# A change to a kernel

A Trainium2 kernel in Tile. Each change is traced through the code before it is run; then its result is given, and at the end why.

## The inputs

The reference program's inputs, by name, type and shape:

~~~text
x: float32 [6250, 128]
src: int32 [100000]
dst: int32 [100000]
edge_attr_64: float32 [100000, 64]
edge_weight1: float32 [100000, 1]
L0_gnn_W_w: float32 [128, 128]
L0_gnn_W_b: float32 [128]
L0_gnn_a_w: float32 [256, 1]
L0_gnn_a_b: float32 [1]
L1_gnn_u: float32 [64, 64]
L1_gnn_W1a: float32 [192, 128]
L1_gnn_b1a: float32 [128]
L1_gnn_W1b: float32 [128, 128]
L1_gnn_b1b: float32 [128]
L1_gnn_W2a: float32 [320, 128]
L1_gnn_b2a: float32 [128]
L1_gnn_W2b: float32 [128, 128]
L1_gnn_b2b: float32 [128]
L2_gnn_Wl1: float32 [128, 256]
L2_gnn_bl1: float32 [256]
L2_gnn_Wr1: float32 [128, 256]
L2_gnn_br1: float32 [256]
L2_gnn_We1: float32 [1, 256]
L2_gnn_att1: float32 [4, 64]
L2_gnn_cb1: float32 [256]
L2_gnn_bng1: float32 [256]
L2_gnn_bnb1: float32 [256]
L2_gnn_pa: float32 []
L2_gnn_Wl2: float32 [256, 128]
L2_gnn_bl2: float32 [128]
L2_gnn_Wr2: float32 [256, 128]
L2_gnn_br2: float32 [128]
L2_gnn_We2: float32 [1, 128]
L2_gnn_att2: float32 [1, 128]
L2_gnn_cb2: float32 [128]
L2_gnn_bng2: float32 [128]
L2_gnn_bnb2: float32 [128]
L2_gnn_skipW: float32 [128, 128]
L2_gnn_skipb: float32 [128]
L3_gnn_W1_in: float32 [256, 128]
L3_gnn_b1_in: float32 [128]
L3_gnn_W2_in: float32 [128, 128]
L3_gnn_b2_in: float32 [128]
L3_gnn_W1_hid: float32 [256, 128]
L3_gnn_b1_hid: float32 [128]
L3_gnn_W2_hid: float32 [128, 128]
L3_gnn_b2_hid: float32 [128]
L3_gnn_W1_out: float32 [256, 128]
L3_gnn_b1_out: float32 [128]
L3_gnn_W2_out: float32 [128, 128]
L3_gnn_b2_out: float32 [128]
~~~

## The kernel

This version passes the check below. Parts that the changes do not touch are left out, as marked.

~~~python
from contextlib import ExitStack
import concourse.bass as bass
import concourse.tile as tile
from concourse import mybir
from concourse._compat import with_exitstack
from concourse.masks import make_identity
F32 = mybir.dt.float32
BF = mybir.dt.bfloat16
I32 = mybir.dt.int32
AF = mybir.ActivationFunctionType
OP = mybir.AluOpType
AX = mybir.AxisListType
PSUM = bass.MemoryType.PSUM
DRAM = bass.MemoryType.DRAM
P = 128
N = 6250
NT = 49
NP = NT * P
# ... lines 19 to 24 stand in the diff
D = 128
HEADS = 4
# ... lines 27 to 39 stand in the diff
        return t
    def column(pool, src, n, name):
        t = pool.tile([n, 1], F32, name=name)
        nc.sync.dma_start(t, bass.AP(tensor=src.tensor, offset=src.offset, ap=[[1, n], [1, 1]]))
        return t
    def gather(dst, table, idx):
        nc.gpsimd.indirect_dma_start(
            out=dst, out_offset=None, in_=table,
            in_offset=bass.IndirectOffsetOnAxis(ap=idx, axis=0),
# ... lines 49 to 66 stand in the diff
    endS = const.tile([P, NT], I32, name="endS")
    endD = const.tile([P, NT], I32, name="endD")
    hasS = const.tile([P, NT], F32, name="hasS")
# ... lines 70 to 77 stand in the diff
            xs = x[:, 7 * g:7 * g + 7, :]
            mean = work.tile([P, 7], F32, name="mean")
            V.tensor_reduce(mean, xs, AX.X, OP.add)
            V.tensor_scalar(mean, mean, 1.0 / D, None, op0=OP.mult)
            xc = work.tile([P, 7, D], F32, name="xc")
            V.tensor_tensor(xc, xs, mean[:, :, None].to_broadcast([P, 7, D]), OP.subtract)
            sq = work.tile([P, 7, D], F32, name="sq")
            S.activation(sq, xc, AF.Square)
            var = work.tile([P, 7], F32, name="var")
            V.tensor_reduce(var, sq, AX.X, OP.add)
            V.tensor_scalar(var, var, 1.0 / D, LN_EPS, op0=OP.mult, op1=OP.add)
            S.activation(var, var, AF.Sqrt)
            V.reciprocal(var, var)
            V.scalar_tensor_tensor(h[:, 7 * g:7 * g + 7, :], xc, 0.0,
                                   var[:, :, None].to_broadcast([P, 7, D]),
                                   op0=OP.max, op1=OP.mult)
        return h
    def transposed(pool, psum, h, blocks=1):
        hT = pool.tile([P, blocks, NP], F32, name="hT")
        for b in range(blocks):
            for i0 in range(0, NT, 4):
                n = min(4, NT - i0)
                pt = psum.tile([P, 4, P], F32, name="pt")
                for j in range(n):
                    nc.tensor.transpose(pt[:, j, :], h[:, i0 + j, b * P:(b + 1) * P], ident)
                S.copy(hT[:, b, i0 * P:(i0 + n) * P], pt[:, :n, :].rearrange("f j n -> f (j n)"))
        return hT
    def project(work, psum, hT, w, bias, width, tables, blocks=1, keep=None):
        for i in range(NT):
            pp = psum.tile([P, 512], F32, name="pp")
            for b in range(blocks):
                nc.tensor.matmul(pp[:, :width], hT[:, b, i * P:(i + 1) * P], w[:, b, :],
                                 start=b == 0, stop=b == blocks - 1)
            if keep is None:
                ev = work.tile([P, width], F32, name="ev")
            else:
                ev = keep[:, i, :]
            V.tensor_tensor(ev, pp[:, :width], bias, OP.add)
            for t, c0, n in tables:
                nc.sync.dma_start(t[i * P:(i + 1) * P, :], ev[:, c0:c0 + n])
    def mask_tile(pool, src, s, name):
        t = pool.tile([P, SUP * 512], BF, name=name)
        nc.sync.dma_start(t, bass.AP(tensor=src.tensor, offset=src.offset + s * SUP * 512,
                                     ap=[[0, P], [1, SUP * 512]]))
        return t
    def rows_of(t, ch):
        return t.rearrange("(ch p c) f -> ch p (c f)", p=P, c=4)[ch]
    def store_rows(work, psum, sc, dst, ch):
        pb = psum.tile([P, 4, P], F32, name="pb")
        for c in range(4):
            nc.tensor.transpose(pb[:, c, :], slots(sc)[:, c, :], ident)
        row = work.tile([P, 4, P], F32, name="row")
        S.copy(row, pb)
        nc.sync.dma_start(rows_of(dst, ch), row.rearrange("p c f -> p (c f)"))
    with ExitStack() as st:
        srt = st.enter_context(tc.tile_pool(name="srt", bufs=1))
        T0 = dram.tile([NP, D], F32, name="T0")
        s_tab = srt.tile([P, NT], F32, name="s_tab")
        d_tab = srt.tile([P, NT], F32, name="d_tab")
        with ExitStack() as sn:
            big = sn.enter_context(tc.tile_pool(name="n0", bufs=1))
            work = sn.enter_context(tc.tile_pool(name="n0w", bufs=2))
            psum = sn.enter_context(tc.tile_pool(name="n0p", bufs=2, space=PSUM))
# ... lines 141 to 143 left out
            asrc = bcast_row(big, a["L0_gnn_a_w"][0:D, :], D, "asrc")
            adst = bcast_row(big, a["L0_gnn_a_w"][D:2 * D, :], D, "adst")
            h = ln_relu(big, work)
            hT = transposed(big, psum, h)
            project(work, psum, hT, w0, b0, D, [(T0, 0, D)], keep=h)
            for tab, row in ((s_tab, asrc), (d_tab, adst)):
                for g in range(NT // 7):
                    pr = work.tile([P, 7, D], F32, name="pr")
                    V.tensor_tensor(pr, h[:, 7 * g:7 * g + 7, :],
                                    row[:, None, :].to_broadcast([P, 7, D]), OP.mult)
                    V.tensor_reduce(tab[:, 7 * g:7 * g + 7], pr, AX.X, OP.add)
        src_i = srt.tile([P, TC], I32, name="src_i")
        dst_i = srt.tile([P, TC], I32, name="dst_i")
        wgt = srt.tile([P, TC], F32, name="wgt")
        nc.sync.dma_start(src_i, a["src"].rearrange("(p t) -> p t", t=TC))
        nc.sync.dma_start(dst_i, a["dst"].rearrange("(p t) -> p t", t=TC))
        nc.sync.dma_start(wgt, a["edge_weight1"].rearrange("(p t) o -> p (t o)", t=TC))
        tri_l = srt.tile([P, P], F32, name="tri_l")
        V.tensor_scalar(tri_l, iof, pid, None, op0=OP.is_lt)
        tri_u = srt.tile([P, P], F32, name="tri_u")
        V.tensor_scalar(tri_u, iof, pid, None, op0=OP.is_gt)
        recS = srt.tile([P, TC, 4], I32, name="recS")
        recD = srt.tile([P, TC, 4], I32, name="recD")
        posS = srt.tile([P, TC], I32, name="posS")
        posD = srt.tile([P, TC], I32, name="posD")
        posE = srt.tile([P, TC], I32, name="posE")
        e_s = srt.tile([P, TC], F32, name="e_s")
# ... lines 171 to 177 stand in the diff
                in_=src, in_offset=None,
            )
            tc.declare_no_dep(ins.ins, group=group, reason="each edge has a row of its own")
            tc.add_to_no_dep_group(group, ins.ins)
            members.append(ins)
        def after_all(ins, members):
            info = mybir.DependencyInfo(mybir.DependencyClass.Sync, mybir.DependencyReason.DATA)
            for m in members:
                tc.add_manual_dep(ins.ins, m.ins.name, info, reason="reads the scattered rows")
        def counting_sort(name, key_i, tab, e_out, pos, end, has, rcnt, each):
            with ExitStack() as ss:
                one = ss.enter_context(tc.tile_pool(name=f"so{name}", bufs=1))
                w = ss.enter_context(tc.tile_pool(name=f"sw{name}", bufs=3))
                hp = ss.enter_context(tc.tile_pool(name=f"sh{name}", bufs=8))
                ps = ss.enter_context(tc.tile_pool(name=f"sp{name}", bufs=1, space=PSUM))
                kf = one.tile([P, TC], F32, name="kf")
                lo = one.tile([P, TC], F32, name="lo")
                hi = one.tile([P, TC], F32, name="hi")
                ti = one.tile([P, TC], I32, name="ti")
                tj = one.tile([P, TC], I32, name="tj")
                V.tensor_copy(kf, key_i)
                V.tensor_scalar(ti, key_i, P - 1, None, op0=OP.bitwise_and)
                V.tensor_copy(lo, ti)
                V.tensor_scalar(tj, key_i, 7, None, op0=OP.logical_shift_right)
                V.tensor_copy(hi, tj)
                def onehots(t, n):
# ... lines 204 to 207 left out
                    oh = w.tile([P, n, NT], BF, name=f"oh{n}")
# ... lines 209 to 212 left out
                ph = ps.tile([P, NT], F32, name="ph")
                for g in range(TC // 8):
                    ol, oh = onehots(8 * g, 8)
# ... lines 216 to 231 left out
                last = one.tile([P, NT], F32, name="last")
# ... lines 233 to 241 left out
                for g in range(TC // 4):
                    t = 4 * g
                    ol, oh = onehots(t, 4)
# ... lines 245 to 252 left out
                    V.tensor_scalar(olt, lr, pid, None, op0=OP.is_equal)
                    same = w.tile([P, 4], F32, name="same")
                    for j in range(4):
                        scr = w.tile([P, P], BF, name="scr")
                        V.scalar_tensor_tensor(scr, kr[:, j, :], kf[:, t + j:t + j + 1], tri_l,
                                               op0=OP.is_equal, op1=OP.mult,
                                               accum_out=same[:, j:j + 1])
                    pd = ps.tile([P, 4, NT], F32, name="pd")
                    for j in range(4):
                        nc.tensor.matmul(pd[:, j, :], ol[:, j, :], oh[:, j, :], start=True,
                                         stop=True)
                    pe = ps.tile([P, 2, 4, NT], F32, name="pe")
# ... lines 265 to 267 left out
                        nc.tensor.matmul(pe[:, 0, j, :], olt[:, j, :], before, start=True,
                                         stop=True)
                        nxt = hp.tile([P, NT], F32, name="nxt")
                        V.tensor_tensor(nxt, before, pd[:, j, :], OP.add)
                        before = nxt
                    sel = w.tile([P, 2, 4, NT], F32, name="sel")
                    V.tensor_tensor(sel, pe, oh[:, None, :, :].to_broadcast([P, 2, 4, NT]), OP.mult)
                    got = w.tile([P, 2, 4], F32, name="got")
                    V.tensor_reduce(got, sel, AX.X, OP.add)
                    V.scalar_tensor_tensor(pos[:, t:t + 4], got[:, 0, :], 1.0, same, op0=OP.add,
                                           op1=OP.add)
# ... lines 279 to 288 stand in the diff
        cur = {}
        def move_dst(t):
            if t % 8 == 0:
                cur["ea"] = ea_pool.tile([P, 8, 64], F32, name="ea")
                nc.sync.dma_start(cur["ea"], ea_in[:, t:t + 8, :])
            V.tensor_scalar(posE[:, t:t + 4], posD[:, t:t + 4], -1.0, None, op0=OP.add)
# ... lines 295 to 301 stand in the diff
            ab = bcast_row(one, a["L0_gnn_a_b"], 1, "ab")
            e = one.tile([P, TC], F32, name="e")
            V.scalar_tensor_tensor(e, e_s, ab, e_d, op0=OP.add, op1=OP.add)
            V.scalar_tensor_tensor(e, e, 0.01, e, op0=OP.mult, op1=OP.max)
            pad = one.tile([P, TC], F32, name="pad")
            V.tensor_scalar(pad, src_i, float(N), -BIG, op0=OP.is_ge, op1=OP.mult)
            V.tensor_tensor(e, e, pad, OP.add)
            mx = one.tile([P, 1], F32, name="mx")
            V.tensor_reduce(mx, e, AX.X, OP.max)
            allmx = one.tile([P, 1], F32, name="allmx")
            nc.gpsimd.partition_all_reduce(allmx, mx, P, bass.bass_isa.ReduceOp.max)
            nmx = one.tile([P, 1], F32, name="nmx")
            V.tensor_scalar(nmx, allmx, -1.0, None, op0=OP.mult)
            sm = one.tile([P, 1], F32, name="sm")
            S.activation(e, e, AF.Exp, bias=nmx, scale=1.0, accum_out=sm)
            allsm = one.tile([P, 1], F32, name="allsm")
            nc.gpsimd.partition_all_reduce(allsm, sm, P, bass.bass_isa.ReduceOp.add)
            V.reciprocal(allsm, allsm)
            V.tensor_copy(recS[:, :, 0], src_i)
            V.tensor_copy(recS[:, :, 1], dst_i)
            V.tensor_scalar(recS[:, :, 2].bitcast(F32), e, allsm, None, op0=OP.mult)
            V.memset(recS[:, :, 3], 0)
        for t in range(TC):
            scatter(R4S, posS[:, t:t + 1], recS[:, t, :], "R4S", mem_s)
# ... lines 326 to 333 stand in the diff
                for k in range(2):
                    t = one.tile([P, TC, 4], I32, name=f"keys{k}")
                    ins = nc.sync.dma_start(
                        t.rearrange("p t w -> p (t w)"),
                        bass.AP(tensor=R.tensor, offset=R.offset + 4 * k,
                                ap=[[TC * 4, P], [1, TC * 4]]))
                    after_all(ins, mem)
                    halves.append(t)
                keep = one.tile([P, TC], BF, name="keep")
                V.tensor_tensor(keep, halves[0][:, :, 0], halves[1][:, :, 0], OP.is_equal)
                nc.sync.dma_start(keep_d.rearrange("(p t) -> p t", t=TC), keep)
                if neg_d is not None:
                    neg = one.tile([P, TC], BF, name="neg")
                    V.tensor_scalar(neg, keep, -1.0, BIG, op0=OP.add, op1=OP.mult)
                    nc.sync.dma_start(neg_d.rearrange("(p t) -> p t", t=TC), neg)
    def load_records(t, R, mem):
        ins = nc.sync.dma_start(
            t.rearrange("p (ch c) w -> p ch (c w)", c=4),
# ... lines 352 to 358 stand in the diff
        return resD[:, 4 * ch + c, 0:1]
    A0 = dram.tile([EP, D], F32, name="A0")
    with ExitStack() as st:
        one = st.enter_context(tc.tile_pool(name="l0", bufs=1))
        w = st.enter_context(tc.tile_pool(name="l0w", bufs=3))
        gp = st.enter_context(tc.tile_pool(name="l0g", bufs=6))
        ps = st.enter_context(tc.tile_pool(name="l0p", bufs=2, space=PSUM))
        resS = one.tile([P, CH * 4, 4], I32, name="resS")
        load_records(resS, R4S, mem_s)
        att = resS.bitcast(F32)
        prev = None
        for ch in range(CH):
            if ch % SUP == 0:
                mk = mask_tile(w, keepS_d, ch // SUP, "mk")
            g = gp.tile([P, 4, D], F32, name="g")
            for c in range(4):
                gather(g[:, c, :], T0, resS[:, 4 * ch + c, 1:2])
            V.tensor_tensor(g, g, att[:, 4 * ch:4 * ch + 4, 2:3].to_broadcast([P, 4, D]), OP.mult)
            pt = ps.tile([P, 4, P], F32, name="pt")
            for c in range(4):
                nc.tensor.transpose(pt[:, c, :], g[:, c, :], ident)
            z = w.tile([P, 512], F32, name="z")
            S.copy(slots(z), pt)
            sc = w.tile([P, 512], F32, name="sc")
            k0 = (ch % SUP) * 512
            V.tensor_tensor_scan(sc, mk[:, k0:k0 + 512], z,
                                 0.0 if prev is None else prev[:, 511:512], OP.mult, OP.add)
            prev = sc
            store_rows(w, ps, sc, A0, ch)
        for i in range(NT):
            g = gp.tile([P, D], F32, name="gn")
# ... lines 390 to 394 left out
    with ExitStack() as st:
        one = st.enter_context(tc.tile_pool(name="l1", bufs=1))
# ... lines 397 to 400 left out
        wb = one.tile([P, D], F32, name="wb")
# ... lines 402 to 413 left out
        with ExitStack() as sn:
            work = sn.enter_context(tc.tile_pool(name="l1n", bufs=2))
            psum = sn.enter_context(tc.tile_pool(name="l1q", bufs=2, space=PSUM))
            h = ln_relu(work, work)
            hT = transposed(one, psum, h)
            project(work, psum, hT, wa, b1a, D, [(T1, 0, D)])
        with ExitStack() as se:
            w = se.enter_context(tc.tile_pool(name="l1w", bufs=3))
            gp = se.enter_context(tc.tile_pool(name="l1g", bufs=6))
            ps = se.enter_context(tc.tile_pool(name="l1p", bufs=2, space=PSUM))
            prev = None
            for ch in range(CH):
                if ch % SUP == 0:
                    mk = mask_tile(w, keepD_d, ch // SUP, "mk")
# ... lines 428 to 438 left out
                pz = ps.tile([P, 4, P], F32, name="pz")
# ... lines 440 to 445 left out
                sc = w.tile([P, 512], F32, name="sc")
                k0 = (ch % SUP) * 512
                V.tensor_tensor_scan(sc, mk[:, k0:k0 + 512], z,
                                     0.0 if prev is None else prev[:, 511:512], OP.mult, OP.add)
                prev = sc
                store_rows(w, ps, sc, A1, ch)
        with ExitStack() as sn:
            w = sn.enter_context(tc.tile_pool(name="l1m", bufs=4))
            ps = sn.enter_context(tc.tile_pool(name="l1r", bufs=2, space=PSUM))
            pu = ps.tile([P, 512], F32, name="py")
            nc.tensor.matmul(pu[:, 0:1], w2u, u0, start=True, stop=True)
            cst = one.tile([P, 1], F32, name="cst")
            V.tensor_tensor(cst, pu[:, 0:1], b2a, OP.add)
            for i in range(NT):
# ... lines 460 to 473 left out
                pz = ps.tile([P, P], F32, name="pz")
# ... lines 475 to 479 left out
                py = ps.tile([P, 512], F32, name="py")
# ... lines 481 to 513 left out
    def attention_pass(name, TL, TR, we, att, heads, dst, width):
        blocks = 2 if heads > 1 else 1
        F = blocks * P
        with ExitStack() as se:
            one = se.enter_context(tc.tile_pool(name=f"{name}o", bufs=1))
            w = se.enter_context(tc.tile_pool(name=f"{name}w", bufs=2))
            gp = se.enter_context(tc.tile_pool(name=f"{name}g", bufs=3))
            ps = se.enter_context(tc.tile_pool(name=f"{name}p", bufs=2, space=PSUM))
# ... lines 522 to 524 left out
            if heads > 1:
# ... lines 526 to 529 left out
                for b in range(blocks):
                    col = column(one, att[2 * b:2 * b + 2, :], P, f"col{b}")
                    for k in range(2):
                        hd = 2 * b + k
                        rows = slice(64 * k, 64 * k + 64)
# ... lines 535 to 540 left out
            else:
                col = column(one, att, P, "col")
# ... lines 543 to 548 left out
            for ch in range(CH):
                if ch % SUP == 0:
                    mk = mask_tile(w, negD_d, ch // SUP, "mk")
                neg = mk[:, (ch % SUP) * 512:(ch % SUP) * 512 + 512]
# ... lines 553 to 566 left out
                    px = ps.tile([P, 4, P], F32, name="pt")
# ... lines 568 to 570 left out
                    pq = ps.tile([P, 4, P], F32, name="pt")
# ... lines 572 to 598 left out
                row = w.tile([P, 4, width], F32, name="row")
                for b in range(blocks):
                    if heads > 1:
                        rb = ps.tile([P, 512], F32, name="ps")
                        pb = ps.tile([P, 512], F32, name="ps")
                        nc.tensor.matmul(pb, sel[:, b, :], p, start=True, stop=True)
                        nc.tensor.matmul(rb, sel[:, b, :], r, start=True, stop=True)
                    else:
                        rb, pb = r, p
# ... lines 608 to 613 left out
                    pk = ps.tile([P, 4, P], F32, name="pb")
# ... lines 615 to 617 left out
                pk = ps.tile([P, 4, P], F32, name="pb")
# ... lines 619 to 644 left out
    with ExitStack() as sn:
        big = sn.enter_context(tc.tile_pool(name="l2n", bufs=1))
        work = sn.enter_context(tc.tile_pool(name="l2m", bufs=2))
        psum = sn.enter_context(tc.tile_pool(name="l2q", bufs=2, space=PSUM))
# ... lines 649 to 652 left out
        for k, nm in ((0, "L2_gnn_bl1"), (1, "L2_gnn_br1")):
# ... lines 654 to 660 left out
        hT = transposed(big, psum, h)
        project(work, psum, hT, wlr, blr, 2 * F1, [(TL1, 0, F1), (TR1, F1, F1)])
        for i in range(NT):
            pp = psum.tile([P, 512], F32, name="pp")
# ... lines 665 to 669 left out
    with ExitStack() as sn:
        big = sn.enter_context(tc.tile_pool(name="l3n", bufs=1))
        work = sn.enter_context(tc.tile_pool(name="l3m", bufs=2))
        psum = sn.enter_context(tc.tile_pool(name="l3q", bufs=2, space=PSUM))
# ... lines 674 to 676 left out
        pa = bcast_row(big, a["L2_gnn_pa"], 1, "pa")
# ... lines 678 to 681 left out
        for k, nm in ((0, "L2_gnn_bl2"), (1, "L2_gnn_br2")):
            nc.sync.dma_start(blr[:, k * D:(k + 1) * D],
                              bass.AP(tensor=a[nm].tensor, offset=a[nm].offset,
                                      ap=[[0, P], [1, D]]))
        y = big.tile([P, NT, F1], F32, name="y")
        attention_nodes(work, A2A, W2A, F1, HEADS, cb, y)
        batch_norm_prelu(work, psum, y, F1, bg, bb, pa)
        yT = transposed(big, psum, y, blocks=2)
        project(work, psum, yT, wlr, blr, 2 * D, [(TL2, 0, D), (TR2, D, D)], blocks=2)
    attention_pass("gb", TL2, TR2, a["L2_gnn_We2"], a["L2_gnn_att2"], 1, A2B, W2B)
    with ExitStack() as sn:
        big = sn.enter_context(tc.tile_pool(name="l4n", bufs=1))
        work = sn.enter_context(tc.tile_pool(name="l4m", bufs=2))
        psum = sn.enter_context(tc.tile_pool(name="l4q", bufs=2, space=PSUM))
        cb = bcast_row(big, a["L2_gnn_cb2"], D, "cb")
        bg = bcast_row(big, a["L2_gnn_bng2"], D, "bg")
        bb = bcast_row(big, a["L2_gnn_bnb2"], D, "bb")
        pa = bcast_row(big, a["L2_gnn_pa"], 1, "pa")
        y = big.tile([P, NT, D], F32, name="y")
        attention_nodes(work, A2B, W2B, D, 1, cb, y)
        batch_norm_prelu(work, psum, y, D, bg, bb, pa)
# ... lines 703 to 773 stand in the diff
    out = np.full((rows, *v.shape[1:]), fill, v.dtype)
    out[:len(v)] = v
    return out
def kernel(**inputs):
    import numpy as np
    import concourse.bacc as bacc
    from concourse.bass_utils import run_bass_kernel_spmd
    nc = bacc.Bacc("TRN2", target_bir_lowering=False, num_devices=1)
    arrays, args = {}, {}
    for name, v in inputs.items():
        v = np.asarray(v)
        if name == "x":
            v = _padded(v, NP, 0)
        elif name in _EDGES:
            v = _padded(v, EP, _EDGES[name])
# ... lines 789 to 793 left out
    with tile.TileContext(nc) as tc:
# ... lines 795 to 797 left out
~~~

## The check

Each version is built for the chip and then run in the instruction-level simulator with its race detector on. The run must end, and the outputs must be finite and agree with the reference within bounds. A version can fail by a data race, a semaphore race, a deadlock, NaN or inf, wrong values, a read of memory that it has not written, or a refusal by the build. The simulator fills memory that was never written with NaN and refuses most reads of bytes that still belong to an earlier tile. Tile gives a tile its slot at its first write; tiles of one tag take their slots in the order in which the code first writes them, while other ready work may be reordered; a deadlock over slots is found when the kernel is built. The race detector takes semaphore waits and drains, with what follows from them, as order. Queue order serves between TensorE's matmuls and transposes, except in the row-tile case below; on another engine it does not order a compute instruction's write after an earlier compute instruction's read, whatever the distance. It also counts as data races, when nothing orders them, two engines on one PSUM bank and 32-partition quadrant, reads included; two matmuls from different row tiles of one tiling mode into one bank and quadrant; and two Pool instructions in which different Q7 cores both read or both write the same 16 partitions, the cores being counted from each operand's start partition. A wait on an engine's compute instruction covers its earlier compute instructions. Most reads of SBUF or PSUM bytes last written under another tensor's name are refused, padding included.

## Change 1, to the kernel above

~~~diff
--- before.py
+++ after.py
@@ -19,6 +19,7 @@
 TAIL = N - (NT - 1) * P
 E = 100000
 TC = 784
+TR = 782
 EP = TC * P
 CH = EP // 512
 SUP = 4
@@ -27,13 +28,110 @@
 BIG = 3.0e38
 LN_EPS = 1e-5
 BN_EPS = 1e-5
+WIN = 128
+def window(k):
+    return min(max(32 * k - 64, 0), NP - WIN)
 @with_exitstack
 def tile_gnn_stack(ctx: ExitStack, tc: tile.TileContext, a: dict, out: bass.AP):
     nc = tc.nc
     V = nc.vector
+    const = ctx.enter_context(tc.tile_pool(name="shared", bufs=1))
+    ident = const.tile([P, P], F32, name="ident")
+    make_identity(nc, ident)
+    iof = const.tile([P, P], F32, name="iof")
+    nc.gpsimd.iota(iof, pattern=[[1, P]], base=0, channel_multiplier=0,
+                   allow_small_or_imprecise_dtypes=True)
+    pid = const.tile([P, 1], F32, name="pid")
+    nc.gpsimd.iota(pid, pattern=[[0, 1]], base=0, channel_multiplier=1,
+                   allow_small_or_imprecise_dtypes=True)
+    ones = const.tile([P, P], F32, name="ones")
+    V.memset(ones, 1.0)
+    ones_tail = const.tile([P, P], F32, name="ones_tail")
+    V.tensor_scalar(ones_tail, pid.to_broadcast([P, P]), float(TAIL), None, op0=OP.is_lt)
+    srcE = const.tile([P, TC], I32, name="srcE")
+    endE = const.tile([P, TC], F32, name="endE")
+    sh = dict(ident=ident, iof=iof, pid=pid, ones=ones, ones_tail=ones_tail, srcE=srcE, endE=endE)
+    dram = ctx.enter_context(tc.tile_pool(name="shared_d", bufs=1, space=DRAM))
+    for nm in ("dw_d", "neg_d", "keep_d"):
+        sh[nm] = dram.tile([256 + EP], BF, name=nm)
+    R = EP // 1024
+    flag = const.tile([P, 1], I32, name="flag")
+    with ExitStack() as st:
+        one = st.enter_context(tc.tile_pool(name="pre", bufs=1))
+        ps = st.enter_context(tc.tile_pool(name="prep", bufs=2, space=PSUM))
+        d_i = one.tile([R, 1024], I32, name="d_i")
+        nc.sync.dma_start(d_i, a["dst"].rearrange("(r j) -> r j", j=1024))
+        s_i = one.tile([R, 1024], I32, name="s_i")
+        nc.scalar.dma_start(s_i, a["src"].rearrange("(r j) -> r j", j=1024))
+        edge_i = one.tile([R, 2], I32, name="edge_i")
+        V.memset(edge_i[:, 0:1], -1)
+        V.memset(edge_i[:, 1:2], 1 << 20)
+        dcol = bass.AP(tensor=a["dst"].tensor, offset=a["dst"].offset + 1023,
+                       ap=[[1024, R - 1], [1, 1]])
+        nc.sync.dma_start(edge_i[1:R, 0:1], dcol)
+        dcol = bass.AP(tensor=a["dst"].tensor, offset=a["dst"].offset + 1024,
+                       ap=[[1024, R - 1], [1, 1]])
+        nc.sync.dma_start(edge_i[0:R - 1, 1:2], dcol)
+        dx = one.tile([R, 1026], F32, name="dx")
+        V.tensor_copy(dx[:, 1:1025], d_i)
+        V.tensor_copy(dx[:, 0:1], edge_i[:, 0:1])
+        V.tensor_copy(dx[:, 1025:1026], edge_i[:, 1:2])
+        wb = one.tile([R, 3], F32, name="wb")
+        nc.gpsimd.iota(wb, pattern=[[32, 3]], base=-64, channel_multiplier=64,
+                       allow_small_or_imprecise_dtypes=True)
+        V.tensor_scalar(wb, wb, 0.0, float(NP - WIN), op0=OP.max, op1=OP.min)
+        dw = one.tile([R, 1024], F32, name="dw")
+        for j, (lo, hi) in enumerate(((0, 256), (256, 768), (768, 1024))):
+            V.tensor_scalar(dw[:, lo:hi], dx[:, 1 + lo:1 + hi], wb[:, j:j + 1], None,
+                            op0=OP.subtract)
+        step = one.tile([R, 1025], F32, name="step")
+        V.tensor_tensor(step, dx[:, 1:1026], dx[:, 0:1025], OP.subtract)
+        ext = one.tile([R, 3], F32, name="ext")
+        V.tensor_reduce(ext[:, 0:1], step, AX.X, OP.min)
+        V.tensor_reduce(ext[:, 1:2], dw, AX.X, OP.min)
+        V.tensor_reduce(ext[:, 2:3], dw, AX.X, OP.max)
+        V.tensor_scalar(ext[:, 0:2], ext[:, 0:2], 0.0, None, op0=OP.is_lt)
+        V.tensor_scalar(ext[:, 2:3], ext[:, 2:3], float(WIN - 1), None, op0=OP.is_gt)
+        bad = one.tile([R, 1], F32, name="bad")
+        V.tensor_reduce(bad, ext, AX.X, OP.add)
+        pf = ps.tile([P, 1], F32, name="pf")
+        nc.tensor.matmul(pf, ones[:R, :], bad, start=True, stop=True)
+        V.tensor_copy(flag, pf)
+        keep = one.tile([R, 1024], BF, name="keep")
+        V.tensor_scalar(keep, step[:, 0:1024], 0.0, None, op0=OP.is_equal)
+        neg = one.tile([R, 1024], BF, name="neg")
+        V.tensor_scalar(neg, keep, -1.0, BIG, op0=OP.add, op1=OP.mult)
+        dwb = one.tile([R, 1024], BF, name="dwb")
+        V.tensor_copy(dwb, dw)
+        for src, nm in ((dwb, "dw_d"), (neg, "neg_d"), (keep, "keep_d")):
+            nc.sync.dma_start(sh[nm][256:256 + EP].rearrange("(r j) -> r j", j=1024), src)
+        last = one.tile([R, 1024], F32, name="last")
+        V.tensor_scalar(last, step[:, 1:1025], 0.0, None, op0=OP.is_gt)
+        V.scalar_tensor_tensor(last, dw, 1.0, last, op0=OP.add, op1=OP.mult)
+        V.tensor_scalar(last, last, -1.0, None, op0=OP.add)
+        sf = one.tile([R, 1024], F32, name="sf")
+        V.tensor_copy(sf, s_i)
+        for nat, col in ((last, endE), (sf, srcE)):
+            for h in range(2):
+                pt = ps.tile([P, 4, P], F32, name="pt")
+                for j in range(4):
+                    q = 4 * h + j
+                    nc.tensor.transpose(pt[:, j, :R], nat[:, q * P:(q + 1) * P], ident[:R, :R])
+                V.tensor_copy(col.rearrange("p (r j) -> p j r", j=8)[:, 4 * h:4 * h + 4, :],
+                              pt[:, :, :R])
+    far = nc.values_load(flag[0:1, 0:1], min_val=0, max_val=3 * R)
+    with tc.If(far == 0) as cond:
+        stack(tc, a, out, sh, True)
+    with cond.Else():
+        stack(tc, a, out, sh, False)
+@with_exitstack
+def stack(ctx: ExitStack, tc: tile.TileContext, a: dict, out: bass.AP, sh: dict, fast: bool):
+    nc = tc.nc
+    V = nc.vector
     S = nc.scalar
-    const = ctx.enter_context(tc.tile_pool(name="const", bufs=1))
-    dram = ctx.enter_context(tc.tile_pool(name="dram", bufs=1, space=DRAM))
+    tag = "f" if fast else "g"
+    const = ctx.enter_context(tc.tile_pool(name=f"{tag}const", bufs=1))
+    dram = ctx.enter_context(tc.tile_pool(name=f"{tag}dram", bufs=1, space=DRAM))
     def bcast_row(pool, src, n, name):
         t = pool.tile([P, n], F32, name=name)
         nc.sync.dma_start(t, bass.AP(tensor=src.tensor, offset=src.offset, ap=[[0, P], [1, n]]))
@@ -49,18 +147,8 @@
         )
     def slots(t):
         return t.rearrange("f (p c) -> f c p", c=4)
-    ident = const.tile([P, P], F32, name="ident")
-    make_identity(nc, ident)
-    iof = const.tile([P, P], F32, name="iof")
-    nc.gpsimd.iota(iof, pattern=[[1, P]], base=0, channel_multiplier=0,
-                   allow_small_or_imprecise_dtypes=True)
-    pid = const.tile([P, 1], F32, name="pid")
-    nc.gpsimd.iota(pid, pattern=[[0, 1]], base=0, channel_multiplier=1,
-                   allow_small_or_imprecise_dtypes=True)
-    ones = const.tile([P, P], F32, name="ones")
-    V.memset(ones, 1.0)
-    ones_tail = const.tile([P, P], F32, name="ones_tail")
-    V.tensor_scalar(ones_tail, pid.to_broadcast([P, P]), float(TAIL), None, op0=OP.is_lt)
+    ident, iof, pid = sh["ident"], sh["iof"], sh["pid"]
+    ones, ones_tail = sh["ones"], sh["ones_tail"]
     x = const.tile([P, NT, D], F32, name="x")
     nc.sync.dma_start(x, a["x"].rearrange("(i p) f -> p i f", p=P))
     resD = const.tile([P, CH * 4, 4], I32, name="resD")
@@ -70,8 +158,11 @@
     hasD = const.tile([P, NT], F32, name="hasD")
     rcntD = const.tile([P, NT], F32, name="rcntD")
     keepS_d = dram.tile([EP], BF, name="keepS_d")
-    keepD_d = dram.tile([EP], BF, name="keepD_d")
-    negD_d = dram.tile([EP], BF, name="negD_d")
+    if fast:
+        keepD_d, negD_d = sh["keep_d"][256:256 + EP], sh["neg_d"][256:256 + EP]
+    else:
+        keepD_d = dram.tile([EP], BF, name="keepD_d")
+        negD_d = dram.tile([EP], BF, name="negD_d")
     def ln_relu(pool, work):
         h = pool.tile([P, NT, D], F32, name="h")
         for g in range(NT // 7):
@@ -171,7 +262,7 @@
         e_d = srt.tile([P, TC], F32, name="e_d")
         R4S = dram.tile([EP + 1, 4], I32, name="R4S")
         R4D = dram.tile([EP + 1, 4], I32, name="R4D")
-        EAD = dram.tile([EP, 64], F32, name="EAD")
+        EAD = a["edge_attr_64"] if fast else dram.tile([EP, 64], F32, name="EAD")
         def scatter(dst, idx, src, group, members):
             ins = nc.gpsimd.indirect_dma_start(
                 out=dst, out_offset=bass.IndirectOffsetOnAxis(ap=idx, axis=0),
@@ -279,10 +370,11 @@
                     V.tensor_copy(e_out[:, t:t + 4], got[:, 1, :])
                     if each is not None:
                         each(t)
-        V.tensor_copy(recD[:, :, 0], dst_i)
-        V.tensor_copy(recD[:, :, 1], src_i)
-        V.tensor_copy(recD[:, :, 2].bitcast(F32), wgt)
-        V.memset(recD[:, :, 3], 0)
+        if not fast:
+            V.tensor_copy(recD[:, :, 0], dst_i)
+            V.tensor_copy(recD[:, :, 1], src_i)
+            V.tensor_copy(recD[:, :, 2].bitcast(F32), wgt)
+            V.memset(recD[:, :, 3], 0)
         ea_pool = st.enter_context(tc.tile_pool(name="ea", bufs=3))
         ea_in = a["edge_attr_64"].rearrange("(p t) f -> p t f", t=TC)
         mem_d, mem_e, mem_s = [], [], []
@@ -295,7 +387,8 @@
             for j in range(4):
                 scatter(R4D, posD[:, t + j:t + j + 1], recD[:, t + j, :], "R4D", mem_d)
                 scatter(EAD, posE[:, t + j:t + j + 1], cur["ea"][:, (t + j) % 8, :], "EAD", mem_e)
-        counting_sort("d", dst_i, d_tab, e_d, posD, endD, hasD, rcntD, move_dst)
+        counting_sort("d", dst_i, d_tab, e_d, posD, endD, hasD, rcntD,
+                      None if fast else move_dst)
         counting_sort("s", src_i, s_tab, e_s, posS, endS, hasS, None, None)
         with ExitStack() as sa:
             one = sa.enter_context(tc.tile_pool(name="att", bufs=1))
@@ -326,8 +419,10 @@
         neg1 = srt.tile([1, 4], I32, name="neg1")
         V.memset(neg1, -1)
         with tc.tile_pool(name="msk", bufs=1) as one:
-            for R, mem, keep_d, neg_d in ((R4D, mem_d, keepD_d, negD_d),
-                                          (R4S, mem_s, keepS_d, None)):
+            orders = [(R4S, mem_s, keepS_d, None)]
+            if not fast:
+                orders.insert(0, (R4D, mem_d, keepD_d, negD_d))
+            for R, mem, keep_d, neg_d in orders:
                 ins = nc.sync.dma_start(R[0:1, :], neg1)
                 mem.append(ins)
                 halves = []
@@ -352,7 +447,17 @@
             bass.AP(tensor=R.tensor, offset=R.offset + 4,
                     ap=[[16, P], [4 * 512, CH], [1, 16]]))
         after_all(ins, mem)
-    load_records(resD, R4D, mem_d)
+    if fast:
+        for w, nm in enumerate(("dst", "src", "edge_weight1")):
+            words = resD.bitcast(F32) if w == 2 else resD
+            v = a[nm] if w < 2 else a[nm].rearrange("e o -> (e o)")
+            with tc.tile_pool(name=f"fl{w}", bufs=1) as one:
+                t = one.tile([P, CH * 4], F32 if w == 2 else I32, name="t")
+                nc.sync.dma_start(t.rearrange("p (ch c) -> p ch c", c=4),
+                                  v.rearrange("(ch p c) -> p ch c", p=P, c=4))
+                V.tensor_copy(words[:, :, w], t)
+    else:
+        load_records(resD, R4D, mem_d)
     def src_of(ch, c):
         return resD[:, 4 * ch + c, 1:2]
     def dst_of(ch, c):
@@ -703,71 +808,221 @@
         for k in range(NT // 7):
             V.tensor_tensor(x[:, 7 * k:7 * k + 7, :], x[:, 7 * k:7 * k + 7, :],
                             y[:, 7 * k:7 * k + 7, :], OP.add)
-    feat = const.tile([P, NT, D], F32, name="feat")
-    for conv, nm in enumerate(("in", "hid", "out")):
-        TA = dram.tile([NP, D], F32, name=f"TA{conv}")
-        TB = dram.tile([NP, D], F32, name=f"TB{conv}")
-        A3 = dram.tile([EP, D], F32, name=f"A3{conv}")
-        with ExitStack() as st:
-            one = st.enter_context(tc.tile_pool(name=f"e{conv}", bufs=1))
-            top = one.tile([P, D], F32, name="top")
-            nc.sync.dma_start(top, a[f"L3_gnn_W1_{nm}"][0:D, :])
-            wab = one.tile([P, 1, 2 * D], F32, name="wab")
-            nc.sync.dma_start(wab[:, 0, D:], a[f"L3_gnn_W1_{nm}"][D:2 * D, :])
-            V.tensor_tensor(wab[:, 0, :D], top, wab[:, 0, D:], OP.subtract)
-            bab = one.tile([P, 2 * D], F32, name="bab")
-            V.memset(bab[:, D:], 0.0)
-            b1 = a[f"L3_gnn_b1_{nm}"]
-            nc.sync.dma_start(bab[:, :D], bass.AP(tensor=b1.tensor, offset=b1.offset,
-                                                  ap=[[0, P], [1, D]]))
-            wo = one.tile([P, D], F32, name="wo")
-            nc.sync.dma_start(wo, a[f"L3_gnn_W2_{nm}"])
-            bo = bcast_row(one, a[f"L3_gnn_b2_{nm}"], D, "bo")
-            with ExitStack() as sn:
-                work = sn.enter_context(tc.tile_pool(name=f"e{conv}n", bufs=2))
-                psum = sn.enter_context(tc.tile_pool(name=f"e{conv}q", bufs=2, space=PSUM))
-                h = ln_relu(work, work) if conv == 0 else feat
-                hT = transposed(work, psum, h)
-                project(work, psum, hT, wab, bab, 2 * D, [(TA, 0, D), (TB, D, D)])
-            w = st.enter_context(tc.tile_pool(name=f"e{conv}w", bufs=3))
-            gp = st.enter_context(tc.tile_pool(name=f"e{conv}g", bufs=4))
-            ps = st.enter_context(tc.tile_pool(name=f"e{conv}p", bufs=2, space=PSUM))
-            prev = None
-            for ch in range(CH):
-                if ch % SUP == 0:
-                    mk = mask_tile(w, negD_d, ch // SUP, "mk")
-                ga = gp.tile([P, 4, D], F32, name="ga")
-                gb = gp.tile([P, 4, D], F32, name="gb")
-                for c in range(4):
-                    gather(ga[:, c, :], TA, dst_of(ch, c))
-                    gather(gb[:, c, :], TB, src_of(ch, c))
-                V.tensor_tensor(ga, ga, gb, OP.add)
-                pt = ps.tile([P, 4, P], F32, name="pt")
-                for c in range(4):
-                    nc.tensor.transpose(pt[:, c, :], ga[:, c, :], ident)
-                z = w.tile([P, 512], F32, name="z")
-                S.activation(slots(z), pt, AF.Relu)
-                pz = ps.tile([P, 512], F32, name="pz")
-                nc.tensor.matmul(pz, wo, z, start=True, stop=True)
-                sc = w.tile([P, 512], F32, name="sc")
-                k0 = (ch % SUP) * 512
-                V.tensor_tensor_scan(sc, mk[:, k0:k0 + 512], pz,
-                                     0.0 if prev is None else prev[:, 511:512], OP.add, OP.max)
-                prev = sc
-                store_rows(w, ps, sc, A3, ch)
-            for i in range(NT):
-                g = gp.tile([P, D], F32, name="gn")
-                gather(g, A3, endD[:, i:i + 1])
-                V.tensor_tensor(g, g, bo, OP.add)
-                if conv < 2:
-                    V.tensor_scalar(feat[:, i, :], g, hasD[:, i:i + 1], 0.0, op0=OP.mult,
-                                    op1=OP.max)
-                else:
-                    V.scalar_tensor_tensor(x[:, i, :], g, hasD[:, i:i + 1], x[:, i, :],
-                                           op0=OP.mult, op1=OP.add)
+    def general_convs():
+        feat = const.tile([P, NT, D], F32, name="feat")
+        for conv, nm in enumerate(("in", "hid", "out")):
+            TA = dram.tile([NP, D], F32, name=f"TA{conv}")
+            TB = dram.tile([NP, D], F32, name=f"TB{conv}")
+            A3 = dram.tile([EP, D], F32, name=f"A3{conv}")
+            with ExitStack() as st:
+                one = st.enter_context(tc.tile_pool(name=f"e{conv}", bufs=1))
+                top = one.tile([P, D], F32, name="top")
+                nc.sync.dma_start(top, a[f"L3_gnn_W1_{nm}"][0:D, :])
+                wab = one.tile([P, 1, 2 * D], F32, name="wab")
+                nc.sync.dma_start(wab[:, 0, D:], a[f"L3_gnn_W1_{nm}"][D:2 * D, :])
+                V.tensor_tensor(wab[:, 0, :D], top, wab[:, 0, D:], OP.subtract)
+                bab = one.tile([P, 2 * D], F32, name="bab")
+                V.memset(bab[:, D:], 0.0)
+                b1 = a[f"L3_gnn_b1_{nm}"]
+                nc.sync.dma_start(bab[:, :D], bass.AP(tensor=b1.tensor, offset=b1.offset,
+                                                      ap=[[0, P], [1, D]]))
+                wo = one.tile([P, D], F32, name="wo")
+                nc.sync.dma_start(wo, a[f"L3_gnn_W2_{nm}"])
+                bo = bcast_row(one, a[f"L3_gnn_b2_{nm}"], D, "bo")
+                with ExitStack() as sn:
+                    work = sn.enter_context(tc.tile_pool(name=f"e{conv}n", bufs=2))
+                    psum = sn.enter_context(tc.tile_pool(name=f"e{conv}q", bufs=2, space=PSUM))
+                    h = ln_relu(work, work) if conv == 0 else feat
+                    hT = transposed(work, psum, h)
+                    project(work, psum, hT, wab, bab, 2 * D, [(TA, 0, D), (TB, D, D)])
+                w = st.enter_context(tc.tile_pool(name=f"e{conv}w", bufs=3))
+                gp = st.enter_context(tc.tile_pool(name=f"e{conv}g", bufs=4))
+                ps = st.enter_context(tc.tile_pool(name=f"e{conv}p", bufs=2, space=PSUM))
+                prev = None
+                for ch in range(CH):
+                    if ch % SUP == 0:
+                        mk = mask_tile(w, negD_d, ch // SUP, "mk")
+                    ga = gp.tile([P, 4, D], F32, name="ga")
+                    gb = gp.tile([P, 4, D], F32, name="gb")
+                    for c in range(4):
+                        gather(ga[:, c, :], TA, dst_of(ch, c))
+                        gather(gb[:, c, :], TB, src_of(ch, c))
+                    V.tensor_tensor(ga, ga, gb, OP.add)
+                    pt = ps.tile([P, 4, P], F32, name="pt")
+                    for c in range(4):
+                        nc.tensor.transpose(pt[:, c, :], ga[:, c, :], ident)
+                    z = w.tile([P, 512], F32, name="z")
+                    S.activation(slots(z), pt, AF.Relu)
+                    pz = ps.tile([P, 512], F32, name="pz")
+                    nc.tensor.matmul(pz, wo, z, start=True, stop=True)
+                    sc = w.tile([P, 512], F32, name="sc")
+                    k0 = (ch % SUP) * 512
+                    V.tensor_tensor_scan(sc, mk[:, k0:k0 + 512], pz,
+                                         0.0 if prev is None else prev[:, 511:512], OP.add, OP.max)
+                    prev = sc
+                    store_rows(w, ps, sc, A3, ch)
+                for i in range(NT):
+                    g = gp.tile([P, D], F32, name="gn")
+                    gather(g, A3, endD[:, i:i + 1])
+                    V.tensor_tensor(g, g, bo, OP.add)
+                    if conv < 2:
+                        V.tensor_scalar(feat[:, i, :], g, hasD[:, i:i + 1], 0.0, op0=OP.mult,
+                                        op1=OP.max)
+                    else:
+                        V.scalar_tensor_tensor(x[:, i, :], g, hasD[:, i:i + 1], x[:, i, :],
+                                               op0=OP.mult, op1=OP.add)
+    if fast:
+        edge_convs(tc, a, x, hasD, sh, ln_relu, transposed, project, bcast_row, column, gather)
+    else:
+        general_convs()
     nc.sync.dma_start(out[0:(NT - 1) * P, :].rearrange("(i p) f -> p i f", p=P),
                       x[:, 0:NT - 1, :])
     nc.sync.dma_start(out[(NT - 1) * P:N, :], x[0:TAIL, NT - 1, :])
+@with_exitstack
+def edge_convs(ctx, tc, a, x, hasD, sh, ln_relu, transposed, project, bcast_row, column, gather):
+    nc = tc.nc
+    V, S = nc.vector, nc.scalar
+    ident, iof, pid, srcE, endE = (sh[k] for k in ("ident", "iof", "pid", "srcE", "endE"))
+    cst = ctx.enter_context(tc.tile_pool(name="ec", bufs=1))
+    dram = ctx.enter_context(tc.tile_pool(name="ecd", bufs=1, space=DRAM))
+    names = ("in", "hid", "out")
+    TA = [dram.tile([NP, D], F32, name=f"TA{c}") for c in range(3)]
+    TB = [dram.tile([NP, D], F32, name=f"TB{c}") for c in range(3)]
+    hrow_d = dram.tile([NP], F32, name="hrow_d")
+    hrow = cst.tile([P, NP], BF, name="hrow")
+    with ExitStack() as st:
+        w = st.enter_context(tc.tile_pool(name="ech", bufs=1))
+        ps = st.enter_context(tc.tile_pool(name="echp", bufs=1, space=PSUM))
+        ph = ps.tile([NT, P], F32, name="ph")
+        nc.tensor.transpose(ph, hasD, ident)
+        hs = w.tile([NT, P], F32, name="hs")
+        V.tensor_copy(hs, ph)
+        nc.sync.dma_start(hrow_d.rearrange("(i p) -> i p", p=P), hs)
+        hb = bcast_row(w, hrow_d, NP, "hb")
+        V.tensor_copy(hrow, hb)
+    wab, bab, wo, bo = [], [], [], []
+    for c, nm in enumerate(names):
+        top = cst.tile([P, D], F32, name=f"top{c}")
+        nc.sync.dma_start(top, a[f"L3_gnn_W1_{nm}"][0:D, :])
+        t = cst.tile([P, 1, 2 * D], F32, name=f"wab{c}")
+        nc.sync.dma_start(t[:, 0, D:], a[f"L3_gnn_W1_{nm}"][D:2 * D, :])
+        V.tensor_tensor(t[:, 0, :D], top, t[:, 0, D:], OP.subtract)
+        wab.append(t)
+        t = cst.tile([P, 2 * D], F32, name=f"bab{c}")
+        V.memset(t[:, D:], 0.0)
+        b1 = a[f"L3_gnn_b1_{nm}"]
+        nc.sync.dma_start(t[:, :D], bass.AP(tensor=b1.tensor, offset=b1.offset,
+                                            ap=[[0, P], [1, D]]))
+        bab.append(t)
+        t = cst.tile([P, D], F32, name=f"wo{c}")
+        nc.sync.dma_start(t, a[f"L3_gnn_W2_{nm}"])
+        wo.append(t)
+        bo.append(column(cst, a[f"L3_gnn_b2_{nm}"], D, f"bo{c}"))
+    with ExitStack() as sn:
+        work = sn.enter_context(tc.tile_pool(name="ecn", bufs=2))
+        psum = sn.enter_context(tc.tile_pool(name="ecq", bufs=2, space=PSUM))
+        h = ln_relu(work, work)
+        hT = transposed(work, psum, h)
+        project(work, psum, hT, wab[0], bab[0], 2 * D, [(TA[0], 0, D), (TB[0], D, D)])
+    w = ctx.enter_context(tc.tile_pool(name="ecw", bufs=3))
+    gp = ctx.enter_context(tc.tile_pool(name="ecg", bufs=6))
+    ap = ctx.enter_context(tc.tile_pool(name="eca", bufs=2))
+    ps = ctx.enter_context(tc.tile_pool(name="ecp", bufs=2, space=PSUM))
+    p1 = ctx.enter_context(tc.tile_pool(name="ec1", bufs=1, space=PSUM))
+    for conv in range(3):
+        agg = ap.tile([P, NP], F32, name="agg")
+        nc.gpsimd.memset(agg, 0.0)
+        masks, live = {}, {}
+        carry = [None]
+        def rows(src, s, name):
+            t = gp.tile([P, SUP * 512], BF, name=name, bufs=3)
+            nc.sync.dma_start(t, bass.AP(tensor=src.tensor, offset=src.offset + s * SUP * 512,
+                                         ap=[[0, P], [1, SUP * 512]]))
+            return t
+        def spread(k):
+            if k % SUP == 0:
+                masks[k // SUP] = (rows(sh["dw_d"], k // SUP, "dwr"),
+                                   rows(sh["neg_d"], k // SUP, "ngr"))
+            c0 = 2 if k == 0 else 0
+            k0 = (k % SUP) * 512
+            gb = gp.tile([P, 4, D], F32, name="gb")
+            for c in range(c0, 4):
+                t = 4 * k - 2 + c
+                gather(gb[:, c, :], TB[conv], srcE[:, t:t + 1])
+            wr = gp.tile([P, D], F32, name="wr")
+            nc.sync.dma_start(wr, TA[conv][window(k):window(k) + WIN, :])
+            oh = w.tile([P, 512], F32, name="oh")
+            V.tensor_scalar(oh[:, c0 * P:], masks[k // SUP][0][:, k0 + c0 * P:k0 + 512], pid, None,
+                            op0=OP.is_equal)
+            pt = ps.tile([P, 512], F32, name="pt")
+            nc.tensor.matmul(pt[:, c0 * P:], wr, oh[:, c0 * P:], start=True, stop=False)
+            for c in range(c0, 4):
+                nc.tensor.matmul(pt[:, c * P:(c + 1) * P], gb[:, c, :], ident, start=False,
+                                 stop=c == 3)
+            z = w.tile([P, 512], F32, name="z")
+            S.activation(z[:, c0 * P:], pt[:, c0 * P:], AF.Relu)
+            live[k] = z
+        def scan(k):
+            c0 = 256 if k == 0 else 0
+            k0 = (k % SUP) * 512
+            z = live.pop(k)
+            pz = ps.tile([P, 512], F32, name="pz")
+            nc.tensor.matmul(pz[:, c0:], wo[conv], z[:, c0:], start=True, stop=True)
+            sc = w.tile([P, 512], F32, name="sc")
+            V.tensor_tensor_scan(sc[:, c0:], masks[k // SUP][1][:, k0 + c0:k0 + 512], pz[:, c0:],
+                                 0.0 if carry[0] is None else carry[0][:, 511:512],
+                                 OP.add, OP.max)
+            carry[0] = sc
+            live[k] = sc
+        def back(k):
+            c0 = 2 if k == 0 else 0
+            sc = live.pop(k)
+            pb = ps.tile([P, 4, P], F32, name="pb", bufs=1)
+            for c in range(c0, 4):
+                nc.tensor.transpose(pb[:, c, :], sc[:, c * P:(c + 1) * P], ident)
+            row = w.tile([P, 4, P], F32, name="row")
+            S.copy(row[:, c0:, :], pb[:, c0:, :])
+            en = w.tile([P, 4, P], F32, name="en")
+            for c in range(c0, 4):
+                t = 4 * k - 2 + c
+                V.tensor_scalar(en[:, c, :], iof, endE[:, t:t + 1], None, op0=OP.is_equal)
+            live[k] = (row, en)
+        def select(k):
+            c0 = 2 if k == 0 else 0
+            row, en = live.pop(k)
+            pa = p1.tile([P, P], F32, name="pa", bufs=2)
+            for c in range(c0, 4):
+                nc.tensor.matmul(pa, row[:, c, :], en[:, c, :], start=c == c0, stop=c == 3)
+            aw = agg[:, window(k):window(k) + WIN]
+            V.tensor_tensor(aw, aw, pa, OP.add)
+        def finish(i):
+            n = slice(i * P, (i + 1) * P)
+            f = w.tile([P, P], F32, name="f")
+            V.scalar_tensor_tensor(f, agg[:, n], bo[conv], hrow[:, n], op0=OP.add, op1=OP.mult)
+            pp = p1.tile([P, 2 * D], F32, name="pp")
+            if conv < 2:
+                S.activation(f, f, AF.Relu)
+                nc.tensor.matmul(pp, f, wab[conv + 1][:, 0, :], start=True, stop=True)
+                ev = w.tile([P, 2 * D], F32, name="ev")
+                V.tensor_tensor(ev, pp, bab[conv + 1], OP.add)
+                nc.scalar.dma_start(TA[conv + 1][n, :], ev[:, :D])
+                nc.scalar.dma_start(TB[conv + 1][n, :], ev[:, D:])
+            else:
+                nc.tensor.transpose(pp[:, :P], f, ident)
+                V.tensor_tensor(x[:, i, :], x[:, i, :], pp[:, :P], OP.add)
+        done = 0
+        for k in range(CH + 3):
+            if k < CH:
+                spread(k)
+            if 0 <= k - 1 < CH:
+                scan(k - 1)
+            if 0 <= k - 2 < CH:
+                back(k - 2)
+            if 0 <= k - 3:
+                select(k - 3)
+                while done < NT and (k - 3 == CH - 1 or (done + 1) * P <= window(k - 2)):
+                    finish(done)
+                    done += 1
 _EDGES = {"src": N, "dst": N, "edge_attr_64": 0, "edge_weight1": 0}
 def _padded(v, rows, fill):
     import numpy as np
~~~

### Trace

1. Hunks in order.
   - Constants: `TR`, `WIN`, `window`.
   - New prologue: shared pool, three DRAM tiles of 256+EP bf16, pools `pre`/`prep`, `flag`, an `If` that builds `stack` twice.
   - Pools renamed with `tag`; the constants come from `sh`.
   - Fast aliases for `keepD_d`, `negD_d`, `EAD`.
   - `recD`, `move_dst` and the R4D masks become general-only.
   - `resD` is filled directly.
   - Old convolutions wrapped in `general_convs`.
   - New `edge_convs`: pools `ec`, `ecd`, `ech`, `echp`, `ecn`, `ecq`, `ecw`, `ecg`, `eca`, `ecp`, `ec1`.

2. Prologue shapes. EP = 784·128 = 100352, so R = 98.
   - `edge_i` is set whole by the two memsets, then rows 1..97 of column 0 and rows 0..96 of column 1 are overwritten by DMA. Tile orders the overlap.
   - `dx` has 1026 columns, written as 0, 1..1024 and 1025.
   - `dw` is written over 0..256, 256..768 and 768..1024, which covers it.
   - All starts are partition 0 for the engines; only DMA touches `edge_i[1:R]`.

3. Do the windows agree? `wb[r,j]` = 64r−64+32j, clamped to 0..6144. Chunk k covers edges 512k−256..512k+255. Row r columns 0..255 belong to k=2r, 256..767 to 2r+1, and the rest to 2r+2. `window(k)` = 32k−64 gives the same three values. For r=97 all three clamp to 6144, and the pad destination 6250 gives 106. Values up to 127 are exact in bf16. Consistent.

4. Transposes. `nat[:, q*P:(q+1)*P]` is [98,128], out `pt[:, j, :R]` with `ident[:R,:R]`. The copy takes only `:R`, all written. Column t=8r+q holds edges 128t+p, which matches `t = 4 * k - 2 + c` in `spread`. `pt` (2 KiB) and `pf` at two buffers take four banks, and the pool closes.

5. Is any edge missed? `CH` = 196, so k=195 ends at edge 100095. Edges 100096..100351 are skipped, but real edges end at 99999. Node 6250 lies outside the output. Its source row in `TB` exists among 6272 rows. Nothing real is lost.

6. DRAM reads in `rows`: the tiles begin with 256 elements that no line writes, since the store goes to `sh[nm][256:256 + EP]`. `rows(..., 0, ...)` reads 0..2047, so 256 elements of NaN fill are carried into `dwr` and `ngr`. Does an instruction compute on them? At k=0, `c0 = 2` and the one-hot reads `k0 + c0 * P` = 256 onward; `scan(0)` reads `k0 + c0` = 256 onward. k=1 starts at 512. No engine consumes the first 256. The DRAM pool is the first one opened, so the bytes held no earlier tile. A plain copy of fill remains; the stated refusal concerns earlier tiles' bytes. This remains the weakest access. Last super tile: 48·2048+2048 = 100352, inside 100608.

7. Fast `resD`. Words 0, 1 and 2 are written from `t`; word 3 is not. Printed readers take `0:1` and `1:2`; the attention reader of the weight is left out. The layout `(ch p c) -> p ch c` equals `load_records`' 512ch+4p+c. When dst is sorted, original order is the sorted order, so `EAD` read from the input matches. `recD` and `posE` have no printed reader in the fast branch.

8. PSUM in `edge_convs`. `echp` and `ecq` are closed. `ecp`: `pt` 2, `pz` 2, `pb` 1; `ec1`: `pa` 2, `pp` 1. That makes 8 banks exactly, each tile at most 2 KiB. Does `pt` accumulate right? One `start=True` matmul writes columns `c0*P:`, then each identity matmul adds 128 columns with `start=False`. The Trainium skill's PSUM page says the first clears the bank's bits and sets those of its columns, so each later one adds. In `pa`, `start=c == c0` opens each group. Right.

9. Math. `wr` (nodes×D) against `oh` (nodes×edges) gives D×edges; `gb` against identity adds the source term. `scan` applies `wo` and runs add-then-max; the first edge has mask −BIG because step from −1 is positive, so the initial 0 drops out. `back` transposes 128 contiguous edges; `en` picks node end edges by window column; `select` gives D×nodes into `agg`. `finish` adds the bias, multiplies by `hrow`, and applies Relu only for conv below 2. This matches the general form.

10. Pipeline by hand. k=0: spread(0). k=1: spread(1), scan(0) pops z0 and stores sc0. k=2: spread(2), scan(1), back(0) stores (row, en). k=3: select(0), then the finish test 128 ≤ `window(1)` = 0 fails. Later selects start at `window(k-2)`, so a finished tile is never added to again: at k=8, `window(6)` = 128 permits finish(0). k=198: select(195), then all remaining finishes run. At most two `sc` are live in three slots; masks lag one chunk with three slots. `pb` has one slot, freed by `S.copy`. No circular wait appears.

11. Next conv: `TA[conv+1]`/`TB[conv+1]` rows are written from the scalar queue; the window read and gathers use those tiles, so Tile's tracking orders them. `agg` has two slots, and the third conv's memset waits on the first one's release. Pool, Vector and Scalar accesses are joined by tracked tiles. No unordered pair is found.

12. Space in the convolution phase:
   - `ecw` 11776·3 = 35328, `ecg` 15360+24576 = 39936, `eca` 50176.
   - `ec` about 21.8 KB, stack constants 38.7 KB, shared 8.4 KB.
   - Total about 194 KB, well under 208 KiB. During `ecn`, h and hT at two slots come to about 100 KB, also fits.
   - In the general branch, earlier phases grow by about 6.3 KB of `srcE`/`endE`; their full totals are not printed.

13. Control. `flag` is copied as int32 from the summed `bad`, then loaded to registers. Both branches reuse pool names such as `srt`; each stack closes its own pools, and nothing printed makes that illegal. The scatter groups are used in separate branches.

14. Weighing. The indexing, banks, accumulation and slots close. The riskiest access is the copy of 256 unwritten DRAM elements per mask, closed for values by `c0 = 2 if k == 0 else 0` and `c0 = 256`. Residual doubt lies there, with the `If` build and word 3 of `resD`. The forecast is a pass with moderate confidence; a refusal of the unwritten read is the likeliest failure.

Verdict before the run: it passes the check (chance of passing: 60 in 100).

### Result

The version produced NaN or inf.

~~~text
NonfiniteError: dw_d_75 has 32768 nan elements, 12.5%
~~~

## Trying a fix

Step 6 found the access: `rows(..., 0, ...)` copies 256 unwritten elements of `dw_d` to 128 partitions, 32768 of 262144, the message's 12.5%. The check refuses the copy itself. The load must start at element 256; `neg_d` goes through the same function and needs the same.

~~~diff
--- before.py
+++ after.py
@@ -937,6 +937,8 @@
         def rows(src, s, name):
             t = gp.tile([P, SUP * 512], BF, name=name, bufs=3)
-            nc.sync.dma_start(t, bass.AP(tensor=src.tensor, offset=src.offset + s * SUP * 512,
-                                         ap=[[0, P], [1, SUP * 512]]))
+            lo = 256 if s == 0 else 0
+            nc.sync.dma_start(t[:, lo:],
+                              bass.AP(tensor=src.tensor, offset=src.offset + s * SUP * 512 + lo,
+                                      ap=[[0, P], [1, SUP * 512 - lo]]))
             return t
         def spread(k):
~~~

The first load now covers elements 256 to 2047, all stored by the prologue, and both readers at k=0 start at column 256. The later loads keep their range. Columns 0 to 255 of the first `dwr` and `ngr` stay unwritten and unread. No tile, bank or slot is added. The remaining risk is a second fault in `edge_convs`, which the refused copy may have hidden behind it. Chance of passing: 80 in 100.

The patched version passed the check.

The patched version passed, which bears out that the unwritten read was the refused one; it was not run on a chip. The patch cures that fault, since the unwritten elements are no longer read. It adds no ordering and gives up no part of the change. The start at 256 for `neg_d` rests on the same store range, and no run tested it alone. The code shows no other place to mend.

## Why change 1 failed

The deciding rule is in the stated check: a version fails by a read of memory that it has not written. It holds for a DMA's own source read, whether or not an engine later uses the copied values. Before the change the masks came from `keepD_d` and `negD_d`, tiles of exactly `EP` elements with no leading padding, stored in full before `mask_tile` read them. On a chip (not run), stray values in the first 256 columns would reach no result.

The trace in hindsight. Step 6 found the exact access and then dismissed it with "the stated refusal concerns earlier tiles' bytes". That was assumed: the check also lists a read of memory that the version has not written, and says such memory holds NaN. Following the consumers (`c0 = 2`, `c0 = 256`) showed that the values would be harmless, not that the DMA's own read would be accepted. The printed store at offset 256 and `offset=src.offset + s * SUP * 512` with `s` = 0 were enough to settle it.

Step 14 leaned on the same point: "closed for values" is true of the consumers but does not make the read acceptable, so the forecast of a pass did not follow, though the step rightly named the unwritten read as the likeliest failure. The counts in steps 8 and 10 hold on recount. Its other doubts, the `If` build and word 3 of `resD`, are in the patched version as well, since the patch touches only `rows`.

To carry over. When a buffer gains leading padding, compare the first element stored with the first element each DMA reads; under this check an unwritten read fails even where no engine uses the copied values.
